# Per-token cross-attention followed by a top-2 mixture-of-experts feed-forward

A Trainium2 kernel in raw Bass, and a series of changes to it. Each change is traced through the code, then its result is given.

The kernel handles 16 tiles of 128 tokens: layer norm, a 16-by-16 attention per token, a second layer norm, top-2 routing over 8 experts, and the expert products on 39 row tiles. In the attention part every compute engine runs the same `STEADY` steps, and `tile_at` and `group_at` give each block of a step its own lag. Queries go to `q_bank(b)`, which alternates between `bank[1]` and `bank[5]`; score halves are transposed into `bank[2]`, copied to `scoresT` and turned back into `bank[3]`. Pool scatters token rows to `routed` by indirect transfers, and the expert loop loads them through 18 `xs` slots and sends results to `expert_out`. All ordering between engines is by counting semaphores such as `q_psum`, `qk_ready`, `sT_psum` and `y_sent`.

## The inputs

The reference program's inputs, by name, type and shape:

~~~text
x: float32 [16, 128, 128]
ctx_1024: float32 [16, 128, 128]
L0_xattn_Wq: float32 [8, 64]
L0_xattn_bq: float32 [64]
L0_xattn_Wk: float32 [8, 64]
L0_xattn_bk: float32 [64]
L0_xattn_Wv: float32 [8, 64]
L0_xattn_bv: float32 [64]
L0_xattn_Wo: float32 [1024, 128]
L0_xattn_bo: float32 [128]
L0_ffn_router_w: float32 [128, 8]
L0_ffn_wv: float32 [8, 128, 512]
L0_ffn_sv: float32 [8, 1, 512]
L0_ffn_w: float32 [8, 128, 512]
L0_ffn_s: float32 [8, 1, 512]
L0_ffn_w1: float32 [8, 512, 128]
L0_ffn_s1: float32 [8, 1, 128]
~~~

## The kernel

This version passes the check below. Parts that the changes do not touch are left out, as marked.

~~~python
import math
from contextlib import ExitStack
import concourse.bass as bass
from concourse import mybir
ALU = mybir.AluOpType
ACT = mybir.ActivationFunctionType
AX_X = mybir.AxisListType.X
F32 = mybir.dt.float32
I32 = mybir.dt.int32
U32 = mybir.dt.uint32
P = 128
NT = 16
G = 4
NG = NT // G
H = 16
HD = 8
DK = 64
E = 8
F = 512
FC = F // P
TOP = 2
ROWW = P + 2
TOKENS = NT * P
REGION = TOKENS + P
TILES = (TOP * TOKENS + E * (P - 1)) // P
SPARE = TOP * G
assert SPARE >= TILES - TOP * TOKENS // P
EARLY_G = NG // 2
EARLY = -(-(TOP * TOKENS * EARLY_G // NG - E * (P - 1)) // P)
MID_G = NG - 1
MID = -(-(TOP * TOKENS * MID_G // NG - E * (P - 1)) // P)
MIDDLE = MID - EARLY
LEFT = TILES - MID
DONE = (NT - 4, NT - 2, NT)
LEVELS = len(DONE)
COVER = [(TOP * TOKENS * t // NT + E * (P - 1)) // P for t in DONE[:-1]]
KEPT = 3
SENT = TILES - KEPT
OWNERS = 27
LAST = NT - DONE[-2]
assert COVER[-1] <= SENT and LAST * TOP == G
assert REGION % P == 0
ROWS = E * REGION + SPARE * P
NOWHERE = 1 << 20
XB = 18
EPS = 1e-5
SCALE = DK ** -0.5
def xattn_moe_kernel(nc, x, ctx, Wq, bq, Wk, bk, Wv, bv, Wo, bo, router_w, wv, sv, w, s, w1, s1, out):
    stack = ExitStack()
    with stack:
        def sb(name, shape, dt=F32):
            return stack.enter_context(nc.sbuf_tensor(name, shape, dt))
        def sem(name):
            return stack.enter_context(nc.semaphore(name))
        bank = [stack.enter_context(nc.psum_tensor(f"bank{i}", [P, 512], F32)) for i in range(8)]
# ... lines 56 to 68 left out
        routed = nc.dram_tensor("routed", [ROWS, ROWW], F32, kind="Internal").ap()
        expert_out = nc.dram_tensor("expert_out", [TOP * TOKENS, P], F32, kind="Internal").ap()
# ... lines 71 to 105 left out
        rstd = sb("rstd", [P, NT])
        shift = sb("shift", [P, NT])
        vtmp = sb("vtmp", [P, NT])
        xn = sb("xn", [P, 2, P])
        xnT = sb("xnT", [P, G, P])
        qk = sb("qk", [P, 2, HD, H * H])
        neg_max = sb("neg_max", [P, 2, H])
        scoresT = sb("scoresT", [P, 2, P])
        shifted = sb("shifted", [P, 2, H, H])
        probs = sb("probs", [P, 2, H, H])
        rowsum = sb("rowsum", [P, 2, H])
        rowinv = sb("rowinv", [P, 2, H])
        pv = sb("pv", [P, 2, H, H, HD])
# ... lines 119 to 130 left out
        xn2 = sb("xn2", [P, G, P])
        xn2T = sb("xn2T", [P, G, P])
        top8 = sb("top8", [P, G, E])
        order = sb("order", [P, G, E], U32)
        r2 = sb("r2", [P, G, E + TOP])
        r3 = sb("r3", [P, G, E + TOP])
        pick = sb("pick", [P, TOP, G, E])
        picked_of = [sb(f"picked{b}", [P, E, G + 1]) for b in range(2)]
        runs = sb("runs", [P, E, G + 1])
        slot_of = sb("slot_of", [P, TOP, G, E])
        pos_of = [sb(f"pos{b}", [P, TOP, G], I32) for b in range(3)]
        over = sb("over", [P, E, NT])
        n_tiles = sb("n_tiles", [P, E])
# ... lines 144 to 202 left out
        setup_pe, setup_dve, setup_step = sem("setup_pe"), sem("setup_dve"), sem("setup_step")
        ln1_mv, ln1_rstd, ln1_shift = sem("ln1_mv"), sem("ln1_rstd"), sem("ln1_shift")
        ln1_eps, ln1_centre = sem("ln1_eps"), sem("ln1_centre")
        ln1_stats = sem("ln1_stats")
        ctx_turned = sem("ctx_turned")
        xn_ready, xnT_psum, xnT_ready = sem("xn_ready"), sem("xnT_psum"), sem("xnT_ready")
        q_psum, qk_ready = sem("q_psum"), sem("qk_ready")
        sT_psum, sT_ready = sem("sT_psum"), sem("sT_ready")
        s_psum, max_ready, s_shifted = sem("s_psum"), sem("max_ready"), sem("s_shifted")
        p_ready, sum_ready, inv_ready, p_normed = (sem(n) for n in ("p_ready", "sum_ready", "inv_ready", "p_normed"))
        pv_pool, pv_dve = sem("pv_pool"), sem("pv_dve")
        zT_psum, zT_ready, o_psum, x2_ready = (sem(n) for n in ("zT_psum", "zT_ready", "o_psum", "x2_ready"))
        sv_ready, bias_psum = sem("sv_ready"), sem("bias_psum")
# ... lines 216 to 219 left out
        xn2_ready, carry_ready, meta_ready = sem("xn2_ready"), sem("carry_ready"), sem("meta_ready")
        rows_ready, xn2T_psum, xn2T_ready, logits_psum = (
            sem(n) for n in ("rows_ready", "xn2T_psum", "xn2T_ready", "logits_psum"))
        logits_shifted, logits_exp, picked_ready, gates_ready, rank_psum, pos_ready = (
            sem(n) for n in ("logits_shifted", "logits_exp", "picked_ready", "gates_ready", "rank_psum", "pos_ready"))
        route_step = sem("route_step")
        scattered = [[sem(f"scattered{g}_{b}") for b in range(2)] for g in range(NG)]
        counts_psum, counts_read, table_step, early_ready, mid_ready, table_ready, spared = (
            sem(n) for n in ("counts_psum", "counts_read", "table_step", "early_ready", "mid_ready", "table_ready", "spared"))
        pool_table, left_ready = sem("pool_table"), sem("left_ready")
        prefilled = [sem(f"prefilled{g}") for g in range(NG)]
        xs_loaded = [sem(f"xs_loaded{b}") for b in range(XB)]
        y_sent = [sem(f"y_sent{b}") for b in range(XB)]
# ... lines 233 to 235 left out
        act_ready, hid_ready, y_psum, yo_ready = (sem(n) for n in ("act_ready", "hid_ready", "y_psum", "yo_ready"))
        CHUNKS = [(0, 4), (4, 4), (8, 4), (12, 2), (14, 2)]
        AFTER = (0, 0, 0, 1, 2)
        assert all(t0 + many <= DONE[a] for (t0, many), a in zip(CHUNKS, AFTER)) and CHUNKS[-1][0] == DONE[-2]
        got_rows = [sem(f"got_rows{n}") for n in range(len(CHUNKS))]
        pair_sum, fin_ready, stored = sem("pair_sum"), sem("fin_ready"), sem("stored")
        cleared, tokens_set, token_step, whose_ready, kept_psum = (
            sem(n) for n in ("cleared", "tokens_set", "token_step", "whose_ready", "kept_psum"))
        POOL_SET, EPS_SET = 17, 8
        SHARES = {3: 4, 6: 8, 7: 6, 10: 8, 11: 6}
        assert sum(SHARES.values()) == E * FC
        AHEAD = 2
        POOL_KEYS = 11
        NORM, LOGITS, PLACES = 6, 7, 8
        EARLY_TABLE = EARLY_G * G + 3
        POOL_TILES = NT - 2
        def sends(n):
            return {9: 2, 10: 3, 11: 5, 12: G * TOP} if n < EARLY_G - 1 else {9: 2, 11: G * TOP}
        def tile_at(g, j, lag):
            t = g * G + (AHEAD + j - lag)
            if isinstance(t, int) and not 0 <= t < NT:
                return None
            return t, (AHEAD + j - lag) % 2
        def quarter_of(j, lag):
            return (AHEAD + j - lag) % G
        def q_bank(b):
            return bank[1 + 4 * b]
        def group_at(g, j, lag):
            if (AHEAD + j - lag) % G:
                return None
            n = g + (AHEAD + j - lag) // G
            return None if isinstance(n, int) and not 0 <= n < NG else (n,)
        def picked_at(n):
            return picked_of[n % 2][:, :, 1:].rearrange("p e t -> p t e")
        def carry_at(n):
            return picked_of[n % 2][:, :, 0]
        def set_of(n):
            return (0, 1, 0, 2)[n]
        def second_on(t):
            return not isinstance(t, int) or t >= 2
        def first_on(t):
            return not isinstance(t, int) or t >= 1
        STEADY = range(-G, NT - AHEAD)
        def got_of(t0, many):
            return got[t0 // G][:, t0 % G * TOP * P:(t0 % G + many) * TOP * P].rearrange("p (t n) -> p t n", t=many)
        def values(eng, t, b, g0, g1):
            many = g1 - g0
            keys = ctx_sb[:, t, :].rearrange("p (g i) -> p g i", g=H)
# ... lines 284 to 286 left out
        def landed(eng, n):
            for half in scattered[n]:
                eng.wait_ge(half, 16 * G * TOP // 2)
        full = (TILES - 3) // XB
        assert TILES - 3 == full * XB
        def ffn_steps(eng, ffn, first, between=None, late=None):
            for k in range(first, XB):
                ffn(0, k)
                if between and k in between:
                    between[k]()
            if full - bool(late) > 1:
                with eng.Fori(1, full - bool(late)) as i:
                    for k in range(XB):
                        ffn(i, k)
            for t in range((full - 1) * XB if late else full * XB, full * XB + 2):
                ffn(t // XB, t % XB)
                for piece in (late or {}).get(1 + t, ()):
                    piece()
        def y_bank(t, c):
            return bank[5] if isinstance(t, int) and t == 1 else bank[5 + c % 2]
# ... lines 307 to 313 left out
        def uses(i, c):
            return i + (c // XB + 1)
        def experts_of(eng, table, at, many):
            table(eng.tensor_tensor_scan(tile_end[:, :], ones[:, 0:E], n_tiles[:, :], 0.0, ALU.mult, ALU.add))
            table(eng.tensor_tensor(passed[:, 0:many, :], tile_no[:, 0:many, :],
# ... lines 319 to 321 left out
            table(eng.tensor_scalar(s_off[:, at], tile_e[:, at], float(E - 1), float(P), ALU.min, ALU.mult))
        def jumps_of(eng, table, at, many):
            table(eng.tensor_tensor(jumps[:, 0:many, :], passed[:, 0:many, :],
                                    jump[:, :].unsqueeze(1).to_broadcast([P, many, E]), ALU.mult))
            table(eng.tensor_reduce(tile_row[:, at], jumps[:, 0:many, :], AX_X, ALU.add))
        def pair_of(n):
            t0, many = CHUNKS[n]
            first = t0 % G * P
            part = fin[:, t0 // G, first:first + many * P].rearrange("p (t d) -> p t d", t=many)
            return got_of(t0, many).rearrange("p t (k d) -> p t k d", k=TOP), part, x_sb[:, t0:t0 + many, :]
        twice = lambda w: w.unsqueeze(1).to_broadcast([w.shape[0], 2, DK])
        SMALL = ((q9[0:HD, :], Wq), (k9[0:HD, :], Wk), (q9[HD:HD + 1, :], bq.unsqueeze(0)),
                 (v9[0:HD, :].rearrange("p (a v) -> p a v", a=2), twice(Wv)), (k9[HD:HD + 1, :], bk.unsqueeze(0)),
                 (v9[HD:HD + 1, :].rearrange("p (a v) -> p a v", a=2), twice(bv.unsqueeze(0))))
        out_rows = out.rearrange("t p d -> p t d")
        with nc.Block() as block:
            @block.sync
            def _(sp):
# ... lines 340 to 358 left out
                def load(i, c):
                    if not (isinstance(i, int) and i == 0):
                        sp.wait_ge(y_sent[c], 16 * i)
                    r0 = sp.value_load(row_off[0:1, bass.ds(i * XB + c, 1)], min_val=0, max_val=ROWS - P)
                    sp.dma_start(xs[:, c, :], routed[bass.ds(r0, P), :]).then_inc(xs_loaded[c], 16)
                blocks = routed[0:E * REGION, :].rearrange("(e q) w -> e q w", e=E)
                for n in range(NG):
                    rows = blocks[:, n * G * P:(n + 1) * G * P, :].rearrange("e (p r) w -> p e (r w)", p=P)
                    sp.dma_start(rows, pad_rows[:, :, :].rearrange("p r w -> p (r w)").unsqueeze(1).to_broadcast([P, E, G * ROWW])).then_inc(
                        prefilled[n], 16)
                kept_rows = expert_out[TOP * P * DONE[-2]:, :].rearrange("(p r) d -> p r d", p=P)
# ... lines 370 to 407 left out
            def _(pool):
# ... lines 409 to 441 left out
                def spare_tile(n):
                    r0 = E * REGION + n * P
                    pool.dma_start(routed[r0:r0 + P, :], pad_rows[:, 0, :]).then_inc(spared, 16)
                for g in range(NG):
# ... lines 446 to 458 left out
                    pool.tensor_tensor(shift[:, at], ones[:, at], vtmp[:, at], ALU.subtract).then_inc(ln1_shift, 1)
                def second_rstd(n, first=0, end=G, done=None):
                    done = n + 1 if done is None else done
                    at, of = slice(n * G + first, n * G + end), slice(first, end)
# ... lines 463 to 465 left out
                    pool.tensor_tensor(vtmp2[:, of], mv2[:, at, 1], eps[:, of], ALU.add).then_inc(eps2_ready, 1)
                    pool.wait_ge(eps2_ready, done)
                    pool.tensor_tensor(rstd2[:, of], vtmp2[:, of], minus_half[:, of], ALU.pow).then_inc(rstd2_ready, 1)
                    pool.wait_ge(rstd2_ready, done)
                    pool.wait_ge(centre2_ready, done)
                    pool.tensor_tensor(shift2[:, of], centre2[:, of], rstd2[:, of], ALU.mult).then_inc(shift2_ready, 1)
                def step(g, j):
                    if a := group_at(g, j, NORM):
                        second_rstd(a[0])
                    a = tile_at(g, j, 1)
                    if a and a[0] < POOL_TILES:
                        t, b = a
                        if t % G == 0:
                            pool.wait_ge(ld_ctx[t // G], 16)
                        pool.wait_ge(p_normed, t + 1)
                        if second_on(t):
                            pool.wait_ge(zT_psum, t - 1)
                        values(pool, t, b, 0, POOL_KEYS).then_inc(pv_pool, 1)
                    for lag in range(PLACES + 1, PLACES + 1 + G):
                        if a := group_at(g, j, lag):
                            to_send = sends(a[0])
                            if lag in to_send:
                                scatters(a[0], max([0] + [to_send[m] for m in to_send if m < lag]), to_send[lag])
                def scatters(n, first, end):
                    if first == 0:
                        pool.wait_ge(prefilled[n], 16)
                        pool.wait_ge(rows_ready, (n + 2) * TOP)
                        pool.wait_ge(meta_ready, (n + 1) * 2)
                        pool.wait_ge(pos_ready, n + 2)
                    rows, pos = rows_of[set_of(n)], pos_of[set_of(n)]
                    for m in range(first, end):
                        if n == EARLY_G and m and m % 2 == 0:
                            for half in scattered[n]:
                                pool.wait_ge(half, 16 * (m // 2))
                        if n >= MID_G and m >= 2:
                            pool.wait_ge(scattered[n][m % 2], 16 * (m // 2))
                        pool.indirect_dma_start(
                            out=routed[:, :],
                            out_offset=bass.IndirectOffsetOnAxis(ap=pos[:, m % TOP, m // TOP:m // TOP + 1], axis=0),
                            in_=rows[:, m // TOP, m % TOP, :], in_offset=None,
                            bounds_check=last_row).then_inc(scattered[n][m % 2], 16)
                done = [0]
                def table(ins):
                    done[0] += 1
                    ins.then_inc(pool_table, 1)
                    pool.wait_ge(pool_table, done[0])
                def left_table(after_mid):
                    pool.wait_ge(mid_ready if after_mid else early_ready, 1)
                    most = float(MIDDLE if after_mid else EARLY)
                    table(pool.tensor_scalar(early_end[:, 1:], tile_end[:, :], most, None, ALU.min))
                    if after_mid:
                        table(pool.tensor_tensor(early[:, 0:E], early[:, 0:E], early_end[:, 1:], ALU.add))
                        table(pool.tensor_tensor(early[:, 0:E], early[:, 0:E], early_end[:, 0:E], ALU.subtract))
                    else:
                        table(pool.tensor_tensor(early[:, 0:E], early_end[:, 1:], early_end[:, 0:E], ALU.subtract))
                        table(pool.tensor_scalar(jump_left[:, :], early[:, 1:E + 1], float(P), float(REGION), ALU.mult, ALU.add))
                    pool.tensor_scalar(left_no[:, :], tile_no[:, 0:LEFT, 0], early[:, 0:1], None,
                                       ALU.add).then_inc(left_ready, 1)
                for t in STEADY:
                    step(t // G, t % G)
                left_table(False)
                scatters(NG - 2, 0, 2)
                second_rstd(NG - 1, 0, G - 1, NG)
                scatters(NG - 2, 2, 4)
                second_rstd(NG - 1, G - 1, G, NG + 1)
                scatters(NG - 2, 4, 6)
                left_table(True)
                scatters(NG - 2, 6, G * TOP)
                scatters(NG - 1, 0, G * TOP)
                def owners(n):
                    c = (SENT + n) % XB
                    pool.wait_ge(xs_loaded[c], 16 * ((SENT + n) // XB + 1))
                    pool.tensor_copy(kept_dest[:, n:n + 1], xs_i[:, c, P:P + 1]).then_inc(token_step, 1)
                    pool.wait_ge(token_step, 2 * n + 1)
                    if n:
                        pool.wait_ge(whose_ready, n)
                    pool.tensor_scalar(not_before[:, :], token_rows[:, :], kept_dest[:, n:n + 1], 0.0,
                                       ALU.subtract, ALU.is_le).then_inc(token_step, 1)
                    pool.wait_ge(token_step, 2 * n + 2)
                    pool.tensor_tensor(whose[:, n, :], not_before[:, 0:LAST * P], not_before[:, 1:],
                                       ALU.subtract).then_inc(whose_ready, 1)
                pool.wait_ge(cleared, 16)
                pool.wait_ge(tokens_set, 1)
                for t in range(SENT):
                    pool.wait_ge(yo_ready, t + 1)
                    if t >= 2:
                        pool.wait_ge(y_sent[(t - 2) % XB], 16 * ((t - 2) // XB + 1))
                    pool.indirect_dma_start(
                        out=expert_out[:, :],
                        out_offset=bass.IndirectOffsetOnAxis(ap=xs_i[:, t % XB, P:P + 1], axis=0),
                        in_=yo[:, t % XB, :], in_offset=None,
                        bounds_check=last_dest, oob_is_err=False).then_inc(y_sent[t % XB], 16)
                    if 0 <= t - OWNERS < KEPT:
                        owners(t - OWNERS)
            @block.scalar
            def _(act):
                act.sem_inc(xn2T_ready, 1)
                act.sem_inc(rows_ready, TOP)
                for to, frm in SMALL[0::2]:
                    act.dma_start(to, frm).then_inc(ld_small, 16)
                act.wait_ge(pool_set, EPS_SET)
                nc.scalar.activation(pause_act[:, :], eps[:, 0:1], ACT.Identity)
                act.dma_start(wo_sb[:, :, :], Wo.rearrange("(c p) n -> p c n", p=P)).then_inc(ld_wo, 16)
                act.dma_start(out_bias[HD:HD + 1, :], bo.unsqueeze(0)).then_inc(ld_bo, 16)
                act.dma_start(sv_rows[:, :], sv.rearrange("e a (c p) -> (e a c) p", p=P)).then_inc(ld_sv, 16)
                act.dma_start(router[:, :], router_w).then_inc(ld_router, 16)
                def turn(g):
                    at = slice(g * G, g * G + G)
                    act.wait_ge(ld_ctx[g], 16)
                    nc.scalar.copy(ctx_ig[:, at, :, :],
                                   ctx_sb[:, at, :].rearrange("p t (h i) -> p t i h", h=H)).then_inc(ctx_turned, 1)
                def load_gelu():
                    nc.scalar.activation(pause_act[:, :], eps[:, 0:1], ACT.Gelu_apprx_tanh)
                def step(g, j):
                    if a := tile_at(g, j, 1):
                        exponentials(a[0])
                    if a := tile_at(g, j, 3):
                        residual(a[0])
                        second_mean(a[0])
                        second_squares(a[0])
                    if a := group_at(g, j, LOGITS):
                        normed(a[0], G // 2)
                    if a := tile_at(g, j, 0):
                        t, b = a
                        act.wait_ge(sT_psum, t + 1)
                        if first_on(t):
                            act.wait_ge(s_psum, t)
                        nc.scalar.copy(scoresT[:, :, :].rearrange("p c t -> p (c t)"),
                                       bank[2][:, 0:2 * P]).then_inc(sT_ready, 1)
                    for n, turns in enumerate(((-1, 0), (-1, 3), (0, 0), (0, 1))):
                        if (g, j) == turns:
                            turn(n)
                    if a := group_at(g, j, LOGITS):
                        turned(a[0])
                    if a := group_at(g, j, PLACES):
                        logits_exponentials(a[0])
                        rows_but_gates(a[0])
                    if a := tile_at(g, j, -2):
                        t, b = a
                        act.wait_ge(xnT_psum, t + 1)
                        if t >= G:
                            act.wait_ge(s_psum, t - (G - 1))
                        nc.scalar.copy(xnT[:, quarter_of(j, -2), :], bank[0][:, 0:P]).then_inc(xnT_ready, 1)
                    if g * G + j in SHARES:
                        value_scales(g * G + j)
                    if a := group_at(g, j, NORM):
                        normed(a[0], 0, G // 2)
                    if a := tile_at(g, j, 2):
                        z_turned(a[0])
                    if a := tile_at(g, j, -3):
                        first_normed(a[0])
                    if a := group_at(g, j, PLACES):
                        gates_in(a[0])
                def value_scales(now):
                    if now == min(SHARES):
                        act.wait_ge(ld_w1, 16)
                        act.wait_ge(sv_ready, 1)
                    first = sum(SHARES[n] for n in SHARES if n < now)
                    for c in range(first, first + SHARES[now]):
                        chunk = w1_sb[:, c * P:c * P + P]
                        nc.scalar.activation(chunk, chunk, ACT.Copy, scale=sv_col[:, c:c + 1]).then_inc(w1_scaled, 1)
# ... lines 627 to 633 left out
                def z_turned(t):
# ... lines 635 to 638 left out
                    if second_on(t):
                        act.wait_ge(o_psum, t - 1)
                    nc.scalar.copy(zT[:, t % 2, :], bank[4][:, 0:P]).then_inc(zT_ready, 1)
                def residual(t):
                    act.wait_ge(o_psum, t + 1)
# ... lines 644 to 653 left out
                def gates_in(n):
                    rows, gates = rows_of[set_of(n)], gates_of[set_of(n)]
                    act.wait_ge(gates_ready, n + 1)
                    nc.scalar.copy(rows[:, :, :, P + 1], gates[:, :, :]).then_inc(meta_ready, 1)
# ... lines 658 to 663 left out
                def normed(n, first=0, end=G, done=None):
                    act.wait_ge(shift2_ready, n + 1 if done is None else done)
                    act.wait_ge(rows_ready, (n + 1) * TOP)
                    act.wait_ge(xn2T_psum, n + 1)
                    for m in range(first, end):
                        t = n * G + m
                        nc.scalar.activation(xn2[:, m, :], x_sb[:, t, :], ACT.Identity, scale=rstd2[:, m:m + 1],
                                             bias=shift2[:, m:m + 1]).then_inc(xn2_ready, 1)
                def turned(n):
                    act.wait_ge(xn2T_psum, n + 2)
                    act.wait_ge(logits_psum, n + 1)
                    nc.scalar.copy(xn2T[:, :, :].rearrange("p t n -> p (t n)"), bank[6][:, :]).then_inc(xn2T_ready, 1)
                def rows_but_gates(n):
                    act.wait_ge(xn2_ready, n * G + G)
                    rows = rows_of[set_of(n)]
                    rows_i = rows[:, :, :, :].bitcast(I32)
                    if n == 2:
                        landed(act, 0)
                    for k in range(TOP):
                        nc.scalar.copy(rows[:, :, k, 0:P], xn2[:, :, :]).then_inc(rows_ready, 1)
                    nc.scalar.copy(rows_i[:, :, :, P], dest[:, bass.ds(n * G, G), :]).then_inc(meta_ready, 1)
                def logits_exponentials(n):
                    act.wait_ge(logits_shifted, n + 1)
                    nc.scalar.activation(r3[:, :, :], r2[:, :, :], ACT.Exp).then_inc(logits_exp, 1)
                def value_weights(t, c):
                    if isinstance(t, int) and t == 0:
                        act.wait_ge(early_ready, 1)
                        act.wait_ge(ld_wv, 16)
                    if isinstance(t, int) and t == EARLY:
                        act.wait_ge(mid_ready, 1)
                    if isinstance(t, int) and t == MID:
                        act.wait_ge(table_ready, 1)
                    at = act.value_load(w_off[0:1, bass.ds(t, 1)], min_val=0, max_val=(E - 1) * F)
                    if second_on(t):
                        act.wait_ge(val_psum, t - 1)
                    nc.scalar.copy(v_tile[:, c % 2, :], v_sb[:, bass.ds(at, F)]).then_inc(v_tile_ready, 1)
                def rows_turned(t, c):
                    act.wait_ge(xsT_psum, t + 1)
                    nc.scalar.copy(xsT[:, c % 2, :], bank[0][:, 0:P]).then_inc(xsT_ready, 1)
                def gelu(t, c):
                    act.wait_ge(gate_psum, t + 1)
                    if second_on(t):
                        act.wait_ge(hid_ready, t - 1)
                    nc.scalar.activation(act_sb[:, c % 2, :], bank[1 + c % 2][:, :],
                                         ACT.Gelu_apprx_tanh).then_inc(act_ready, 1)
# ... lines 709 to 744 left out
                gelu(2, 2)
                normed(NG - 1, G - 1, G, NG + 1)
                rows_turned(4, 4)
                turned(NG - 1)
                value_weights(4, 4)
                gelu(3, 3)
                logits_exponentials(NG - 1)
                load_gelu()
                rows_turned(5, 5)
                value_weights(5, 5)
                gelu(4, 4)
                rows_but_gates(NG - 1)
                rows_turned(6, 6)
                value_weights(6, 6)
                gelu(5, 5)
                gates_in(NG - 1)
                ffn_steps(act, ffn, 4)
                for n, (t0, many) in enumerate(CHUNKS[:-1]):
                    act.wait_ge(fin_ready, n + 1)
                    act.dma_start(out_rows[:, t0:t0 + many, :], x_sb[:, t0:t0 + many, :]).then_inc(stored, 16)
            @block.tensor
            def _(pe):
                pe.sem_inc(logits_psum, 1)
                pe.sem_inc(xn2T_psum, 1)
                def keep_warm(many, at=bank[7]):
                    for _ in range(many):
                        nc.tensor.matmul(at[:, 0:P], ident[:, :], ident[:, :], start=True, stop=True)
                pe.wait_ge(pool_set, 2)
                keep_warm(9)
                pe.wait_ge(ld_small, 16 * len(SMALL))
                nc.tensor.transpose(bank[0][0:DK, 0:HD + 1], q9[:, :], ident[0:HD + 1, 0:HD + 1])
                nc.tensor.transpose(bank[0][0:DK, 16:17 + HD], k9[:, :], ident[0:HD + 1, 0:HD + 1])
                nc.tensor.transpose(bank[0][:, 32:33 + HD], v9[:, :], ident[0:HD + 1, 0:HD + 1]).then_inc(setup_pe, 1)
                keep_warm(6)
                pe.wait_ge(setup_dve, 1)
                nc.tensor.matmul(bank[1][:, 0:HD + 1], qT_rep[:, :, :].rearrange("p h i -> p (h i)"), kT[:, :],
                                 start=True, stop=True)
                nc.tensor.matmul(bank[1][:, 16:17 + HD], bq_rep[:, :], kT[:, :], start=True, stop=True).then_inc(setup_pe, 1)
                keep_warm(4)
                pe.wait_ge(setup_dve, 2)
                def value_product():
                    pe.wait_ge(ld_sv, 16)
                    nc.tensor.transpose(bank[6][:, 0:E * FC], sv_rows[:, :], ident[0:E * FC, 0:E * FC])
                    pe.wait_ge(ld_wo, 16)
                    many = 2 * HD + 1
                    for c in range(HD):
                        mm = nc.tensor.matmul(bank[4][:, c * many:(c + 1) * many], wo_sb[:, c, :], wv2[:, :],
                                              start=True, stop=True)
                    mm.then_inc(setup_pe, 1)
                def value_turned():
                    pe.wait_ge(setup_dve, 4)
                    nc.tensor.transpose(bank[7][:, 0:P], o_projT[:, :], ident[:, :])
                    nc.tensor.transpose(bank[7][0:HD, P:2 * P], out_biasT[:, :], ident[:, :]).then_inc(setup_pe, 1)
                def step(g, j):
                    t_now = g * G + j
                    if a := tile_at(g, j, -1):
                        t, b = a
                        pe.wait_ge(xnT_ready, t + 1)
                        if second_on(t):
                            pe.wait_ge(qk_ready, t - 1)
                        elif t == 0:
                            pe.wait_ge(setup_dve, 3)
                        nc.tensor.matmul(q_bank(b)[:, 0:P], xnT[:, quarter_of(j, -1), :],
                                         q_proj[:, 0:HD, :].rearrange("p i h -> p (i h)"),
                                         start=True, stop=True).then_inc(q_psum, 1)
                    if isinstance(g, int) and (g, j) == (-1, AHEAD):
                        value_product()
                    if a := tile_at(g, j, -2):
                        t, b = a
                        pe.wait_ge(xn_ready, t + 1)
                        if first_on(t):
                            pe.wait_ge(xnT_ready, t)
                        nc.tensor.transpose(bank[0][:, 0:P], xn[:, b, :], ident[:, :]).then_inc(xnT_psum, 1)
                        if isinstance(t, int) and t < 2:
                            keep_warm(2)
                    if a := tile_at(g, j, 0):
                        t, b = a
                        if first_on(t):
                            pe.wait_ge(sT_ready, t)
                        pe.wait_ge(qk_ready, t + 1)
                        for c in range(2):
                            part = bank[2][:, c * P:(c + 1) * P]
                            for i in range(HD):
                                mm = nc.tensor.matmul(part, qk[:, b, i, c * P:(c + 1) * P], ident[:, :],
                                                      start=(i == 0), stop=(i == HD - 1), is_transpose=True)
                        mm.then_inc(sT_psum, 1)
                    if a := group_at(g, j, LOGITS):
                        second_turn(a[0])
                    if a := tile_at(g, j, 0):
                        t, b = a
                        if first_on(t):
                            pe.wait_ge(s_shifted, t)
                        nc.tensor.matmul(bank[3][:, 0:H * H], xnT[:, quarter_of(j, 0), :],
                                         q_proj[:, HD, :].unsqueeze(2).to_broadcast([P, H, H]), start=True, stop=False)
                    if a := group_at(g, j, PLACES):
                        places(a[0])
                    if a := tile_at(g, j, 2):
                        value_sum(a[0])
                    if a := tile_at(g, j, 0):
                        t, b = a
                        pe.wait_ge(sT_ready, t + 1)
                        for c in range(2):
                            mm = nc.tensor.matmul(bank[3][:, c * P:(c + 1) * P], scoresT[:, c, :], ident[:, :],
                                                  start=False, stop=(c == 1), is_transpose=True)
                        mm.then_inc(s_psum, 1)
                    if a := group_at(g, j, LOGITS):
                        router_product(a[0])
                    if a := tile_at(g, j, 2):
                        output_sum(a[0])
                    if t_now == EARLY_TABLE:
# ... lines 855 to 859 left out
                def value_sum(t):
                    if not first_on(t):
                        pe.wait_ge(sv_ready, 1)
                        pe.wait_ge(ld_bo, 16)
                        nc.tensor.matmul(bank[6][:, 64:65], out_bias[:, :], ones[0:HD + 1, 0:1],
                                         start=True, stop=True).then_inc(bias_psum, 1)
                    pe.wait_ge(pv_dve, t + 1)
                    if t < POOL_TILES:
# ... lines 868 to 870 left out
                    for key in range(H):
                        if t == NT - 1 and key == H // 2:
                            pe.wait_ge(pv_dve, NT + 1)
                        mm = nc.tensor.matmul(bank[4][:, 0:P], pv[:, t % 2, key, :, :].rearrange("p h i -> p (h i)"), ident[:, :],
                                              start=(key == 0), stop=(key == H - 1), is_transpose=True)
                    mm.then_inc(zT_psum, 1)
                def output_sum(t):
                    pe.wait_ge(zT_ready, t + 1)
                    o = bank[4][:, P:2 * P]
                    nc.tensor.matmul(o, zT[:, t % 2, :], o_proj[:, :], start=True, stop=False)
                    nc.tensor.matmul(o, bias_col[:, :].to_broadcast([P, P]), ident[:, :], start=False, stop=False,
                                     is_transpose=True)
                    nc.tensor.matmul(o, ident[:, :], x_sb[:, t, :], start=False, stop=True).then_inc(o_psum, 1)
                def second_turn(n):
                    pe.wait_ge(xn2T_ready, n + 1)
                    for m in range(G):
                        pe.wait_ge(xn2_ready, n * G + (m + 1))
                        mm = nc.tensor.transpose(bank[6][:, m * P:m * P + P], xn2[:, m, :], ident[:, :])
                    mm.then_inc(xn2T_psum, 1)
                def router_product(n):
                    pe.wait_ge(xn2T_ready, n + 2)
                    pe.wait_ge(pos_ready, n + 1)
                    if n >= EARLY_G:
                        pe.wait_ge(counts_read, n - EARLY_G + 1)
                    for m in range(G):
                        mm = nc.tensor.matmul(bank[7][:, m * E:m * E + E], xn2T[:, m, :], router[:, :],
                                              start=True, stop=True)
                    mm.then_inc(logits_psum, 1)
                def places(n):
                    pe.wait_ge(picked_ready, n + 1)
                    rank = bank[7][:, 64:64 + G * E]
                    nc.tensor.matmul(rank, before[:, :], picked_at(n), start=True, stop=False)
                    nc.tensor.matmul(rank, ones[:, :], runs[:, :, 0:G].rearrange("p e t -> p t e"),
                                     start=False, stop=True).then_inc(rank_psum, 1)
# ... lines 905 to 996 left out
                for n in range(KEPT):
                    pe.wait_ge(whose_ready, n + 1)
                    pe.wait_ge(yo_ready, SENT + n + 1)
                    for m in range(LAST):
                        mm = nc.tensor.matmul(bank[7][:, m * P:m * P + P], whose[:, n, m * P:m * P + P], yo[:, (SENT + n) % XB, :],
                                              start=False, stop=(n == KEPT - 1 and m == LAST - 1))
                mm.then_inc(kept_psum, 1)
            @block.vector
            def _(dve):
                v = nc.vector
                chain = [0]
                def small(ins):
                    chain[0] += 1
                    ins.then_inc(setup_step, 1)
                    dve.wait_ge(setup_step, chain[0])
                dve.sem_inc(pos_ready, 1)
                small(v.memset(wv2[:, :], 0.0))
                small(v.memset(keep[:, :, :], 1.0))
                small(v.memset(keep[:, :, 0], 0.0))
                small(v.memset(early_end[:, 0:1], 0.0))
                small(v.memset(early[:, E:], 0.0))
                small(v.memset(next_region[:, :, :], float(REGION)))
                small(v.memset(next_region[:, 0:LEVELS - 1, E - 1:], -float((E - 1) * REGION)))
# ... lines 1020 to 1044 left out
                v.scalar_tensor_tensor(q_proj[:, :, :], bank[1][:, 16:17 + HD].unsqueeze(2).to_broadcast([P, HD + 1, H]),
                                       SCALE / P, q_proj[:, :, :], ALU.mult, ALU.add).then_inc(setup_dve, 1)
                for n in range(1, 2):
                    statistics(n)
# ... lines 1049 to 1059 left out
                CHAIN = 15
# ... lines 1061 to 1114 left out
                def wide(x):
                    return x.unsqueeze(2).to_broadcast
# ... lines 1117 to 1167 left out
                def table(ins):
                    tab[0] += 1
                    ins.then_inc(table_step, 1)
                    dve.wait_ge(table_step, tab[0])
# ... lines 1172 to 1200 left out
                def levels(x):
                    return x.rearrange("p (a e) -> p a e", a=LEVELS)
# ... lines 1203 to 1250 left out
                def gated(t, c):
# ... lines 1252 to 1255 left out
                    v.scalar_tensor_tensor(yo[:, c % XB, :], y_bank(t, c)[:, 0:P], xs[:, c % XB, P + 1:P + 2],
                                           s1_sb[:, bass.ds(off, P)], ALU.mult, ALU.mult).then_inc(yo_ready, 1)
                def ffn(i, k):
                    if a := ffn_tile(i, k, 2, (2,)):
                        gate_weights(*a[:2])
# ... lines 1261 to 1283 left out
                gated(1, 1)
                gate_weights(4, 4)
                hidden(3, 3)
                maxima(NG - 1)
                gated(2, 2)
                gate_weights(5, 5)
                ranked(NG - 1)
                gate_weights(6, 6)
                hidden(4, 4)
                gated(3, 3)
                positions(NG - 1)
                hidden(5, 5)
                gated(4, 4)
                def add_pairs(n):
                    two, part, _ = pair_of(n)
                    dve.wait_ge(got_rows[n], 16)
                    v.tensor_tensor(part, two[:, :, 0, :], two[:, :, 1, :], ALU.add).then_inc(pair_sum, 1)
                def add_rows(n):
                    _, part, at = pair_of(n)
                    dve.wait_ge(pair_sum, n + 1)
                    v.tensor_tensor(at, at, part, ALU.add).then_inc(fin_ready, 1)
                FINAL = {33: (lambda: add_pairs(0),), 34: (lambda: add_rows(0),), 35: (lambda: add_pairs(1),),
                         36: (lambda: add_rows(1), lambda: add_pairs(2)), 37: (lambda: add_rows(2),)}
                ffn_steps(dve, ffn, 4, {6: late_ends, 7: late_tiles, 8: late_passed, 9: late_experts, 10: late_offsets, 11: late_rows}, late=FINAL)
                add_pairs(3)
                add_rows(3)
                add_pairs(4)
                _, part, at = pair_of(4)
                dve.wait_ge(pair_sum, len(CHUNKS))
                dve.wait_ge(kept_psum, 1)
                v.tensor_tensor(at, part, bank[7][:, 0:LAST * P].rearrange("p (t d) -> p t d", t=LAST), ALU.add).then_inc(fin_ready, 1)
_INS = ['x', 'ctx_1024', 'L0_xattn_Wq', 'L0_xattn_bq', 'L0_xattn_Wk', 'L0_xattn_bk', 'L0_xattn_Wv', 'L0_xattn_bv',
        'L0_xattn_Wo', 'L0_xattn_bo', 'L0_ffn_router_w', 'L0_ffn_wv', 'L0_ffn_sv', 'L0_ffn_w', 'L0_ffn_s',
        'L0_ffn_w1', 'L0_ffn_s1']
_OUTS = [((16, 128, 128), 'float32')]
def kernel(**inputs):
# ... lines 1320 to 1325 left out
    for name in _INS:
        a = _np.ascontiguousarray(inputs[name])
        arrays[f"in_{name}_dram"] = a
        args.append(nc.dram_tensor(f"in_{name}_dram", a.shape, _mybir.dt.from_np(a.dtype), kind="ExternalInput").ap())
    for i, (shape, dtype) in enumerate(_OUTS):
        dt = _mybir.dt.from_np(_np.dtype(dtype))
        args.append(nc.dram_tensor(f"out_{i}_dram", shape, dt, kind="ExternalOutput").ap())
# ... lines 1333 to 1337 left out
~~~

## The check

Each version is built for the chip and then run in the instruction-level simulator with its race detector on. The run must end, and the outputs must be finite and agree with the reference within bounds. A version can fail by a data race (a PSUM bank conflict among them), a semaphore race, a deadlock, NaN or inf, wrong values, a read of memory that it has not written, or a refusal by the build. The simulator fills memory that was never written with NaN and refuses most reads of bytes that still belong to an earlier tile.

## Change 1, to the kernel above

~~~diff
--- before.py
+++ after.py
@@ -494,11 +494,9 @@
                         pool.wait_ge(pos_ready, n + 2)
                     rows, pos = rows_of[set_of(n)], pos_of[set_of(n)]
                     for m in range(first, end):
-                        if n == EARLY_G and m and m % 2 == 0:
+                        if n >= EARLY_G and m and m % 2 == 0:
                             for half in scattered[n]:
                                 pool.wait_ge(half, 16 * (m // 2))
-                        if n >= MID_G and m >= 2:
-                            pool.wait_ge(scattered[n][m % 2], 16 * (m // 2))
                         pool.indirect_dma_start(
                             out=routed[:, :],
                             out_offset=bass.IndirectOffsetOnAxis(ap=pos[:, m % TOP, m // TOP:m // TOP + 1], axis=0),
~~~

The change makes `scatters` wait, for every group from `EARLY_G` on and before each even `m` above zero, on both semaphores of `scattered[n]`, and drops the per-parity wait for groups from `MID_G`. Two things are to be checked: whether each semaphore of `scattered[n]` has at most one scatter in flight, and whether every awaited count `16 * (m // 2)` is reached by scatters already issued.

`NG` is 4, so `EARLY_G` is 2 and `MID_G` is 3, and the line concerns groups 2 and 3 with `G * TOP` = 8 scatters each. Scatter m adds 16 to `scattered[n][m % 2]`. Before trips 2, 4 and 6 each half has received one, two and three scatters, and the waits there ask both halves for 16, 32 and 48. Trips m and m + 1 then go out on different halves. The Trainium skill's page "DMA: Bandwidth & Descriptors" warns that two transfers in flight on one semaphore can fill a count early; here no half carries two.

The dropped line asked, at an odd m, for `16 * (m // 2)` on half 1. That is the value already awaited at m - 1, and nothing is added to half 1 in between. Group 2 is called from 0, 2, 4 and 6, so no call begins on an odd trip; group 3 is one call from 0.

Each awaited count belongs to scatters that Pool issued on earlier trips. Each half ends at 64, which is the `16 * G * TOP // 2` of `landed`.

Verdict: it passes the check.

Result: the version passed the check.

## Change 2, to the kernel above

~~~diff
--- before.py
+++ after.py
@@ -109,6 +109,7 @@
         xn = sb("xn", [P, 2, P])
         xnT = sb("xnT", [P, G, P])
         qk = sb("qk", [P, 2, HD, H * H])
+        key_bias = sb("key_bias", [P, H * H])
         neg_max = sb("neg_max", [P, 2, H])
         scoresT = sb("scoresT", [P, 2, P])
         shifted = sb("shifted", [P, 2, H, H])
@@ -206,7 +207,7 @@
         ln1_stats = sem("ln1_stats")
         ctx_turned = sem("ctx_turned")
         xn_ready, xnT_psum, xnT_ready = sem("xn_ready"), sem("xnT_psum"), sem("xnT_ready")
-        q_psum, qk_ready = sem("q_psum"), sem("qk_ready")
+        q_psum, qk_ready, bias_ready = sem("q_psum"), sem("qk_ready"), sem("bias_ready")
         sT_psum, sT_ready = sem("sT_psum"), sem("sT_ready")
         s_psum, max_ready, s_shifted = sem("s_psum"), sem("max_ready"), sem("s_shifted")
         p_ready, sum_ready, inv_ready, p_normed = (sem(n) for n in ("p_ready", "sum_ready", "inv_ready", "p_normed"))
@@ -604,8 +605,13 @@
                         t, b = a
                         act.wait_ge(xnT_psum, t + 1)
                         if t >= G:
-                            act.wait_ge(s_psum, t - (G - 1))
+                            act.wait_ge(q_psum, t - (G - 1))
                         nc.scalar.copy(xnT[:, quarter_of(j, -2), :], bank[0][:, 0:P]).then_inc(xnT_ready, 1)
+                    if a := tile_at(g, j, -1):
+                        t, b = a
+                        act.wait_ge(q_psum, t + 1)
+                        nc.scalar.copy(key_bias[:, :].rearrange("p (h g) -> p h g", h=H),
+                                       q_bank(b)[:, P:P + H].unsqueeze(2).to_broadcast([P, H, H])).then_inc(bias_ready, 1)
                     if g * G + j in SHARES:
                         value_scales(g * G + j)
                     if a := group_at(g, j, NORM):
@@ -804,8 +810,8 @@
                             pe.wait_ge(qk_ready, t - 1)
                         elif t == 0:
                             pe.wait_ge(setup_dve, 3)
-                        nc.tensor.matmul(q_bank(b)[:, 0:P], xnT[:, quarter_of(j, -1), :],
-                                         q_proj[:, 0:HD, :].rearrange("p i h -> p (i h)"),
+                        nc.tensor.matmul(q_bank(b)[:, 0:P + H], xnT[:, quarter_of(j, -1), :],
+                                         q_proj[:, :, :].rearrange("p i h -> p (i h)"),
                                          start=True, stop=True).then_inc(q_psum, 1)
                     if isinstance(g, int) and (g, j) == (-1, AHEAD):
                         value_product()
@@ -821,21 +827,18 @@
                         t, b = a
                         if first_on(t):
                             pe.wait_ge(sT_ready, t)
+                        pe.wait_ge(bias_ready, t + 1)
                         pe.wait_ge(qk_ready, t + 1)
                         for c in range(2):
                             part = bank[2][:, c * P:(c + 1) * P]
+                            nc.tensor.matmul(part, key_bias[:, c * P:(c + 1) * P], ident[:, :],
+                                             start=True, stop=False, is_transpose=True)
                             for i in range(HD):
                                 mm = nc.tensor.matmul(part, qk[:, b, i, c * P:(c + 1) * P], ident[:, :],
-                                                      start=(i == 0), stop=(i == HD - 1), is_transpose=True)
+                                                      start=False, stop=(i == HD - 1), is_transpose=True)
                         mm.then_inc(sT_psum, 1)
                     if a := group_at(g, j, LOGITS):
                         second_turn(a[0])
-                    if a := tile_at(g, j, 0):
-                        t, b = a
-                        if first_on(t):
-                            pe.wait_ge(s_shifted, t)
-                        nc.tensor.matmul(bank[3][:, 0:H * H], xnT[:, quarter_of(j, 0), :],
-                                         q_proj[:, HD, :].unsqueeze(2).to_broadcast([P, H, H]), start=True, stop=False)
                     if a := group_at(g, j, PLACES):
                         places(a[0])
                     if a := tile_at(g, j, 2):
@@ -843,9 +846,11 @@
                     if a := tile_at(g, j, 0):
                         t, b = a
                         pe.wait_ge(sT_ready, t + 1)
+                        if first_on(t):
+                            pe.wait_ge(s_shifted, t)
                         for c in range(2):
                             mm = nc.tensor.matmul(bank[3][:, c * P:(c + 1) * P], scoresT[:, c, :], ident[:, :],
-                                                  start=False, stop=(c == 1), is_transpose=True)
+                                                  start=True, stop=True, is_transpose=True)
                         mm.then_inc(s_psum, 1)
                     if a := group_at(g, j, LOGITS):
                         router_product(a[0])
~~~

The change computes the bias columns in the query matmul, copies them to `key_bias` on the scalar engine, and adds them in `bank[2]` instead of `bank[3]`. Two things are to be checked: whether the scalar engine's read of `q_bank(b)` is kept apart from the vector engine's accesses to that bank, and whether `key_bias` keeps one tile's values until the tensor engine has read them.

The query matmul raises `q_psum`. Pool cannot read PSUM and the scalar engine's `step` forms no `qk`, so it is the vector engine, in lines left out, that forms `qk` from `q_bank(b)`. Its read lies between `q_psum` t + 1 and `qk_ready` t + 1, since the tensor engine overwrites the bank behind `pe.wait_ge(qk_ready, t - 1)`. The new scalar copy waits only on `act.wait_ge(q_psum, t + 1)`. Earlier in that step the lag 0 block handles tile t - 1, and its `sT_psum` wait brings `qk_ready` no further than t. For tile 0, at g = -1 and j = 1, lag 0 gives tile -1 and there is no such wait.

One increment of `q_psum` therefore releases both readers on `bank[1]`, over all 128 partitions. The Trainium skill's page "PSUM — Partial Sum Buffer" counts two engines on one bank and quadrant as a collision, reads against reads and disjoint columns included, and colliding reads can return wrong data.

`key_bias` itself is kept: its copy for tile t + 1 follows the scalar wait for `sT_psum` t + 1, which the tensor engine raises after both reads. The two unordered reads of `q_bank(b)` remain.

Verdict: it fails with a data race.

Result: the version failed with a data race.

~~~text
PsumBankConflict: PSUM bank conflict (core 0): Activation READ(bank1) and the earlier DVE READ(bank1) both use PSUM bank 1, partitions 0-31, and nothing orders them: the earlier instruction is DVE instruction #33 and engine Activation is only synchronized with DVE instructions through #24. Two engines may not access one 2048-byte PSUM bank within the same 32-partition quadrant at the same time, reads included and whether or not their bytes overlap (here partitions 0-127 on DVE and 0-127 on Activation): the bank is one single-ported RAM per partition and the hardware does not arbitrate. On trn2 the NEFF runs to completion and NRT reports TRAINIUM_NC_ERROR_TYPE_PSUM_COLLISION (NRT_EXEC_COMPLETED_WITH_ERR, code 1004), a colliding read can return corrupted data and a colliding Activation or DVE write is mostly dropped; measured for every pairing of a PE write, an Activation read or write and a DVE read or write in one block, clean across quadrants and across banks. Order the two with a semaphore wait, or put them on different banks. (neuron-cc's scheduler fences such pairs, in a pass concourse does not run; Tile serializes the accesses to each PSUM bank.)
[cut]
~~~

## Change 3, to the kernel above

~~~diff
--- before.py
+++ after.py
@@ -109,6 +109,7 @@
         xn = sb("xn", [P, 2, P])
         xnT = sb("xnT", [P, G, P])
         qk = sb("qk", [P, 2, HD, H * H])
+        key_bias = sb("key_bias", [P, H * H])
         neg_max = sb("neg_max", [P, 2, H])
         scoresT = sb("scoresT", [P, 2, P])
         shifted = sb("shifted", [P, 2, H, H])
@@ -206,7 +207,7 @@
         ln1_stats = sem("ln1_stats")
         ctx_turned = sem("ctx_turned")
         xn_ready, xnT_psum, xnT_ready = sem("xn_ready"), sem("xnT_psum"), sem("xnT_ready")
-        q_psum, qk_ready = sem("q_psum"), sem("qk_ready")
+        q_psum, qk_ready, bias_ready = sem("q_psum"), sem("qk_ready"), sem("bias_ready")
         sT_psum, sT_ready = sem("sT_psum"), sem("sT_ready")
         s_psum, max_ready, s_shifted = sem("s_psum"), sem("max_ready"), sem("s_shifted")
         p_ready, sum_ready, inv_ready, p_normed = (sem(n) for n in ("p_ready", "sum_ready", "inv_ready", "p_normed"))
@@ -587,6 +588,9 @@
                         normed(a[0], G // 2)
                     if a := tile_at(g, j, 0):
                         t, b = a
+                        act.wait_ge(qk_ready, t + 1)
+                        nc.scalar.copy(key_bias[:, :].rearrange("p (h g) -> p h g", h=H),
+                                       q_bank(b)[:, P:P + H].unsqueeze(2).to_broadcast([P, H, H])).then_inc(bias_ready, 1)
                         act.wait_ge(sT_psum, t + 1)
                         if first_on(t):
                             act.wait_ge(s_psum, t)
@@ -604,7 +608,7 @@
                         t, b = a
                         act.wait_ge(xnT_psum, t + 1)
                         if t >= G:
-                            act.wait_ge(s_psum, t - (G - 1))
+                            act.wait_ge(q_psum, t - (G - 1))
                         nc.scalar.copy(xnT[:, quarter_of(j, -2), :], bank[0][:, 0:P]).then_inc(xnT_ready, 1)
                     if g * G + j in SHARES:
                         value_scales(g * G + j)
@@ -804,8 +808,8 @@
                             pe.wait_ge(qk_ready, t - 1)
                         elif t == 0:
                             pe.wait_ge(setup_dve, 3)
-                        nc.tensor.matmul(q_bank(b)[:, 0:P], xnT[:, quarter_of(j, -1), :],
-                                         q_proj[:, 0:HD, :].rearrange("p i h -> p (i h)"),
+                        nc.tensor.matmul(q_bank(b)[:, 0:P + H], xnT[:, quarter_of(j, -1), :],
+                                         q_proj[:, :, :].rearrange("p i h -> p (i h)"),
                                          start=True, stop=True).then_inc(q_psum, 1)
                     if isinstance(g, int) and (g, j) == (-1, AHEAD):
                         value_product()
@@ -830,12 +834,6 @@
                         mm.then_inc(sT_psum, 1)
                     if a := group_at(g, j, LOGITS):
                         second_turn(a[0])
-                    if a := tile_at(g, j, 0):
-                        t, b = a
-                        if first_on(t):
-                            pe.wait_ge(s_shifted, t)
-                        nc.tensor.matmul(bank[3][:, 0:H * H], xnT[:, quarter_of(j, 0), :],
-                                         q_proj[:, HD, :].unsqueeze(2).to_broadcast([P, H, H]), start=True, stop=False)
                     if a := group_at(g, j, PLACES):
                         places(a[0])
                     if a := tile_at(g, j, 2):
@@ -843,9 +841,11 @@
                     if a := tile_at(g, j, 0):
                         t, b = a
                         pe.wait_ge(sT_ready, t + 1)
+                        if first_on(t):
+                            pe.wait_ge(s_shifted, t)
                         for c in range(2):
                             mm = nc.tensor.matmul(bank[3][:, c * P:(c + 1) * P], scoresT[:, c, :], ident[:, :],
-                                                  start=False, stop=(c == 1), is_transpose=True)
+                                                  start=True, stop=True, is_transpose=True)
                         mm.then_inc(s_psum, 1)
                     if a := group_at(g, j, LOGITS):
                         router_product(a[0])
~~~

The change removes the bias matmul into `bank[3]`, widens the query matmul by `H` columns, and has the scalar engine copy those columns to `key_bias` after `qk_ready`. Two things are to be checked: whether the scores in `bank[3]` hold every term the softmax result depends on, and whether the copy out of `q_bank(b)` finishes before the tensor engine next writes that bank.

The removed matmul added `q_proj[:, HD, :]` through `unsqueeze(2).to_broadcast([P, H, H])`, so for a query h it put one number on all 16 keys. That column comes from the `bk` row of `k9`; the key-dependent part, `q_proj[:, 0:HD, :]`, still goes through `qk`. `neg_max` and `rowsum` hold one value per row of `H` keys, and softmax over a row is unchanged by a constant on that row. `key_bias` has no reader, so the scores lose that term, but the softmax result does not change. Both transposes into `bank[3]` now use `start=True` on disjoint columns, behind the `s_shifted` wait.

The widened matmul writes 9 × 16 = 144 columns, and the copy reads 128 to 143 after `qk_ready` t + 1. The tensor engine next writes that bank for tile t + 2, one step later. Before that it has passed `pe.wait_ge(sT_ready, t + 1)`, raised by the `scoresT` copy that follows the `key_bias` copy on the scalar engine's strict FIFO queue.

With the `bank[3]` matmul gone, an `xnT` quarter is last read by the query matmul, which `q_psum` at t - 3 covers.

Verdict: it passes the check.

Result: the version passed the check.

## Change 4, on top of change 3

~~~diff
--- before.py
+++ after.py
@@ -825,12 +825,17 @@
                         t, b = a
                         if first_on(t):
                             pe.wait_ge(sT_ready, t)
+                        pe.wait_ge(bias_ready, t + 1)
                         pe.wait_ge(qk_ready, t + 1)
                         for c in range(2):
                             part = bank[2][:, c * P:(c + 1) * P]
                             for i in range(HD):
-                                mm = nc.tensor.matmul(part, qk[:, b, i, c * P:(c + 1) * P], ident[:, :],
-                                                      start=(i == 0), stop=(i == HD - 1), is_transpose=True)
+                                nc.tensor.matmul(part, qk[:, b, i, c * P:(c + 1) * P], ident[:, :],
+                                                 start=(i == 0), stop=False, is_transpose=True)
+                            if c == 0:
+                                pe.wait_ge(bias_ready, t + 1)
+                            mm = nc.tensor.matmul(part, key_bias[:, c * P:(c + 1) * P], ident[:, :],
+                                                  start=False, stop=True, is_transpose=True)
                         mm.then_inc(sT_psum, 1)
                     if a := group_at(g, j, LOGITS):
                         second_turn(a[0])
~~~

The change adds `key_bias` to the scores as a closing transpose into each half of `bank[2]`, with waits on `bias_ready` before the tile's transposes and before that read. Two things are to be checked: whether the scalar engine can always reach `bias_ready` `t + 1` while the tensor engine waits there, and whether `key_bias` stays unchanged until both halves have been read.

The copy that raises `bias_ready` heads the scalar engine's lag 0 block, behind `act.wait_ge(qk_ready, t + 1)` and ahead of `act.wait_ge(sT_psum, t + 1)`. The tensor engine waits for the same `qk_ready` count here, on a query matmul that it issued one step earlier. Ahead of the copy stand `exponentials` of tile t - 1, whose `s_psum` was raised a step before, and `residual` of tile t - 3, whose `o_psum` count comes from `output_sum` a step before. `normed` asks for `xn2T_psum` n + 1, which is the initial 1 plus n earlier turns. None of these needs the tensor engine to be past its wait.

`mm` is now the closing transpose, and the one with c = 1 raises `sT_psum`. Matmuls complete in program order, as the Trainium skill's page "TensorE: Matmul & The Clock Gate" states, so that count follows both reads of `key_bias`. The copy for tile t + 1 comes a step later, after the scalar wait for `sT_psum` t + 1.

Each closing fp32 transpose has `start=False` on columns its own half has just written, so it adds to them.

Verdict: it passes the check.

Result: the version passed the check.

## Change 5, on top of change 1

~~~diff
--- before.py
+++ after.py
@@ -34,9 +34,8 @@
 DONE = (NT - 4, NT - 2, NT)
 LEVELS = len(DONE)
 COVER = [(TOP * TOKENS * t // NT + E * (P - 1)) // P for t in DONE[:-1]]
-KEPT = 3
+KEPT = 2
 SENT = TILES - KEPT
-OWNERS = 27
 LAST = NT - DONE[-2]
 assert COVER[-1] <= SENT and LAST * TOP == G
 assert REGION % P == 0
@@ -134,6 +133,7 @@
         order = sb("order", [P, G, E], U32)
         r2 = sb("r2", [P, G, E + TOP])
         r3 = sb("r3", [P, G, E + TOP])
+        euler = sb("euler", [P, G, E + TOP])
         pick = sb("pick", [P, TOP, G, E])
         picked_of = [sb(f"picked{b}", [P, E, G + 1]) for b in range(2)]
         runs = sb("runs", [P, E, G + 1])
@@ -223,6 +223,7 @@
         logits_shifted, logits_exp, picked_ready, gates_ready, rank_psum, pos_ready = (
             sem(n) for n in ("logits_shifted", "logits_exp", "picked_ready", "gates_ready", "rank_psum", "pos_ready"))
         route_step = sem("route_step")
+        euler_set = sem("euler_set")
         scattered = [[sem(f"scattered{g}_{b}") for b in range(2)] for g in range(NG)]
         counts_psum, counts_read, table_step, early_ready, mid_ready, table_ready, spared = (
             sem(n) for n in ("counts_psum", "counts_read", "table_step", "early_ready", "mid_ready", "table_ready", "spared"))
@@ -239,6 +240,7 @@
         assert all(t0 + many <= DONE[a] for (t0, many), a in zip(CHUNKS, AFTER)) and CHUNKS[-1][0] == DONE[-2]
         got_rows = [sem(f"got_rows{n}") for n in range(len(CHUNKS))]
         pair_sum, fin_ready, stored = sem("pair_sum"), sem("fin_ready"), sem("stored")
+        pool_sum = sem("pool_sum")
         cleared, tokens_set, token_step, whose_ready, kept_psum = (
             sem(n) for n in ("cleared", "tokens_set", "token_step", "whose_ready", "kept_psum"))
         POOL_SET, EPS_SET = 17, 8
@@ -329,6 +331,10 @@
             first = t0 % G * P
             part = fin[:, t0 // G, first:first + many * P].rearrange("p (t d) -> p t d", t=many)
             return got_of(t0, many).rearrange("p t (k d) -> p t k d", k=TOP), part, x_sb[:, t0:t0 + many, :]
+        def pairs_of(eng, n, done):
+            two, part, _ = pair_of(n)
+            eng.wait_ge(got_rows[n], 16)
+            eng.tensor_tensor(part, two[:, :, 0, :], two[:, :, 1, :], ALU.add).then_inc(done, 1)
         twice = lambda w: w.unsqueeze(1).to_broadcast([w.shape[0], 2, DK])
         SMALL = ((q9[0:HD, :], Wq), (k9[0:HD, :], Wk), (q9[HD:HD + 1, :], bq.unsqueeze(0)),
                  (v9[0:HD, :].rearrange("p (a v) -> p a v", a=2), twice(Wv)), (k9[HD:HD + 1, :], bk.unsqueeze(0)),
@@ -519,6 +525,10 @@
                         table(pool.tensor_scalar(jump_left[:, :], early[:, 1:E + 1], float(P), float(REGION), ALU.mult, ALU.add))
                     pool.tensor_scalar(left_no[:, :], tile_no[:, 0:LEFT, 0], early[:, 0:1], None,
                                        ALU.add).then_inc(left_ready, 1)
+                def last_exponentials():
+                    pool.wait_ge(euler_set, 1)
+                    pool.wait_ge(logits_shifted, NG)
+                    pool.tensor_tensor(r3[:, :, :], euler[:, :, :], r2[:, :, :], ALU.pow).then_inc(logits_exp, 1)
                 for t in STEADY:
                     step(t // G, t % G)
                 left_table(False)
@@ -529,6 +539,7 @@
                 scatters(NG - 2, 4, 6)
                 left_table(True)
                 scatters(NG - 2, 6, G * TOP)
+                last_exponentials()
                 scatters(NG - 1, 0, G * TOP)
                 def owners(n):
                     c = (SENT + n) % XB
@@ -546,15 +557,18 @@
                 pool.wait_ge(tokens_set, 1)
                 for t in range(SENT):
                     pool.wait_ge(yo_ready, t + 1)
-                    if t >= 2:
-                        pool.wait_ge(y_sent[(t - 2) % XB], 16 * ((t - 2) // XB + 1))
+                    if t % 2:
+                        pool.wait_ge(y_sent[(t - 1) % XB], 16 * ((t - 1) // XB + 1))
                     pool.indirect_dma_start(
                         out=expert_out[:, :],
                         out_offset=bass.IndirectOffsetOnAxis(ap=xs_i[:, t % XB, P:P + 1], axis=0),
                         in_=yo[:, t % XB, :], in_offset=None,
                         bounds_check=last_dest, oob_is_err=False).then_inc(y_sent[t % XB], 16)
-                    if 0 <= t - OWNERS < KEPT:
-                        owners(t - OWNERS)
+                    if t == COVER[0] + 1:
+                        for n in range(KEPT):
+                            owners(n)
+                for n in range(3, len(CHUNKS)):
+                    pairs_of(pool, n, pool_sum)
             @block.scalar
             def _(act):
                 act.sem_inc(xn2T_ready, 1)
@@ -746,17 +760,14 @@
                 turned(NG - 1)
                 value_weights(4, 4)
                 gelu(3, 3)
-                logits_exponentials(NG - 1)
-                load_gelu()
                 rows_turned(5, 5)
                 value_weights(5, 5)
+                rows_but_gates(NG - 1)
                 gelu(4, 4)
-                rows_but_gates(NG - 1)
                 rows_turned(6, 6)
                 value_weights(6, 6)
                 gelu(5, 5)
-                gates_in(NG - 1)
-                ffn_steps(act, ffn, 4)
+                ffn_steps(act, ffn, 4, {4: lambda: gates_in(NG - 1)})
                 for n, (t0, many) in enumerate(CHUNKS[:-1]):
                     act.wait_ge(fin_ready, n + 1)
                     act.dma_start(out_rows[:, t0:t0 + many, :], x_sb[:, t0:t0 + many, :]).then_inc(stored, 16)
@@ -1008,6 +1019,7 @@
                     ins.then_inc(setup_step, 1)
                     dve.wait_ge(setup_step, chain[0])
                 dve.sem_inc(pos_ready, 1)
+                v.memset(euler[:, :, :], math.e).then_inc(euler_set, 1)
                 small(v.memset(wv2[:, :], 0.0))
                 small(v.memset(keep[:, :, :], 1.0))
                 small(v.memset(keep[:, :, 0], 0.0))
~~~

The change keeps two tiles back instead of three, moves the last group's exponentials to the Pool engine, adds a `pairs_of` there for the last two chunks, and thins the `y_sent` waits. Two things are to be checked: whether the `y_sent` waits still bound the sends in flight as needed, and whether Pool's writes to `fin` are ordered against the vector engine's `add_pairs` and `add_rows`.

Before an odd t, Pool waits for send t - 1 at `16 * ((t - 1) // XB + 1)`, the count that send itself completes on its slot. Odd sends are not awaited in this loop, but a slot comes round only after 18 tiles, and `sp.wait_ge(y_sent[c], 16 * i)` still stands before its `xs` rows are reloaded. The thinned waits are reachable, and slot reuse stays guarded.

`pairs_of(pool, n, pool_sum)` runs for n = 3 and 4 and writes `part`. For chunk 3, tiles 12 and 13, that is columns 0 to 255 of `fin[:, 3]`. The vector engine still calls `add_pairs(3)` and `add_pairs(4)`, which write the same `part` after the same `got_rows[n]` at 16. Pool raises `pool_sum`, and no printed line waits on it; the vector engine's own `pair_sum` says nothing about Pool.

Once `got_rows[3]` reaches 16, both engines may write those 256 columns, and `add_rows(3)` reads them with Pool's write unordered. Both adds take the same rows in fp32, so the stored sums may well agree; the race detector's ordering rule is what is broken.

Verdict: it fails with a data race.

Result: the version failed with a data race.

~~~text
RaceCondition: Single-core race (core 0)
WRITE(qk) without proper synchronization with prior op WRITE(qk) which is Pool instruction #166, but this WRITE is only synchronized with Pool instructions through #160.
Prior Instruction I-1080 :  PL TensorTensor wait:S[got_rows3]>=16 out=[dt.float32@qk_set+3072:[[4096, 128], [1, 256]]] in=[dt.float32@pv_set+3072:[[4096, 128], [256, 2], [1, 128]], dt.float32@pv_set+3200:[[4096, 128], [256, 2], [1, 128]]] op=AluOpType.add  update:S[pool_sum]++1
Current Instruction I-7368 : DVE TensorTensor wait:S[got_rows3]>=16 out=[dt.float32@qk_set+3072:[[4096, 128], [1, 256]]] in=[dt.float32@pv_set+3072:[[4096, 128], [256, 2], [1, 128]], dt.float32@pv_set+3200:[[4096, 128], [256, 2], [1, 128]]] op=AluOpType.add  update:S[pair_sum]++1
~~~

## Change 6, on top of change 4

~~~diff
--- before.py
+++ after.py
@@ -808,8 +808,8 @@
                             pe.wait_ge(qk_ready, t - 1)
                         elif t == 0:
                             pe.wait_ge(setup_dve, 3)
-                        nc.tensor.matmul(q_bank(b)[:, 0:P + H], xnT[:, quarter_of(j, -1), :],
-                                         q_proj[:, :, :].rearrange("p i h -> p (i h)"),
+                        nc.tensor.matmul(q_bank(b)[:, 0:P], xnT[:, quarter_of(j, -1), :],
+                                         q_proj[:, 0:HD, :].rearrange("p i h -> p (i h)"),
                                          start=True, stop=True).then_inc(q_psum, 1)
                     if isinstance(g, int) and (g, j) == (-1, AHEAD):
                         value_product()
@@ -825,7 +825,6 @@
                         t, b = a
                         if first_on(t):
                             pe.wait_ge(sT_ready, t)
-                        pe.wait_ge(bias_ready, t + 1)
                         pe.wait_ge(qk_ready, t + 1)
                         for c in range(2):
                             part = bank[2][:, c * P:(c + 1) * P]
~~~

The change narrows the query matmul back to the first `P` columns of `q_bank(b)` and removes the earlier of the two `bias_ready` waits on the tensor engine. Two things are to be checked: whether the columns `P:P + H` that the scalar engine copies to `key_bias` hold the tile's bias, and whether the wait under `c == 0` precedes every read of `key_bias`.

The narrowed matmul writes `q_bank(b)[:, 0:P]`, that is `HD` × `H` = 128 columns, from `q_proj[:, 0:HD, :]`. The scalar copy is untouched and reads `q_bank(b)[:, P:P + H]`, columns 128 to 143. For tile 0 the bank is `bank[1]`. The printed setup writes to it cover `bank[1][:, 0:HD + 1]`, columns 0 to 8, and `bank[1][:, 16:17 + HD]`, columns 16 to 24. The expert loop, whose `gelu` reads `bank[1 + c % 2]`, comes after the attention steps.

No printed write reaches columns 128 to 143 before tile 0's copy. `act.wait_ge(qk_ready, t + 1)` is met all the same, since `qk` needs only the first 128 columns, and the copy then reads PSUM that this kernel has not written. On a chip those columns hold whatever was left there, and `key_bias` would carry it into the scores.

The second place holds. The wait under `c == 0` precedes the first transpose that reads `key_bias`, and the one with c = 1 is later in the same tensor program. The fault is the missing write alone.

Verdict: it reads memory that it has not written, or goes out of bounds.

Result: the version read memory that it had not written, or went out of bounds.

~~~text
RuntimeError: Attempt to read data for psum tensor bank1 (id: 2) accessed memory that's uninitialized
~~~

## Change 7, on top of change 4

~~~diff
--- before.py
+++ after.py
@@ -608,7 +608,7 @@
                         t, b = a
                         act.wait_ge(xnT_psum, t + 1)
                         if t >= G:
-                            act.wait_ge(q_psum, t - (G - 1))
+                            act.wait_ge(s_psum, t - (G - 1))
                         nc.scalar.copy(xnT[:, quarter_of(j, -2), :], bank[0][:, 0:P]).then_inc(xnT_ready, 1)
                     if g * G + j in SHARES:
                         value_scales(g * G + j)
@@ -825,7 +825,6 @@
                         t, b = a
                         if first_on(t):
                             pe.wait_ge(sT_ready, t)
-                        pe.wait_ge(bias_ready, t + 1)
                         pe.wait_ge(qk_ready, t + 1)
                         for c in range(2):
                             part = bank[2][:, c * P:(c + 1) * P]
~~~

The change makes the scalar engine's reuse of an `xnT` quarter wait on `s_psum` instead of `q_psum`, and removes the earlier of the tensor engine's two `bias_ready` waits. Two things are to be checked: whether the wait under `c == 0` orders both reads of `key_bias` after its copy, and whether `s_psum` at `t - (G - 1)` is reachable there and covers the quarter's last read.

For tile t the tensor engine issues eight `qk` transposes, then, under `c == 0`, `pe.wait_ge(bias_ready, t + 1)`, then the first transpose that reads `key_bias`. The read with c = 1 is later in the same program, so this single wait stands ahead of both. The eight transposes before it read `qk`, covered by `qk_ready`, and the constant `ident`, and write `bank[2]`, covered by `sT_ready`. The scalar copy waits on `qk_ready` t + 1 and not on `sT_psum` of this tile, so it does not need the half-built scores.

The reuse of an `xnT` quarter for tile t happens in a step whose lag 0 tile is t - 2. Earlier in that step the scalar engine has passed `act.wait_ge(s_psum, t)` with that tile, a count of t - 2. The new wait asks for t - 3, already reached.

The quarter held tile t - 4, whose only reader is its query matmul. The tensor engine issues the transposes that raise `s_psum` to t - 3 after that matmul and completes matmuls in program order, so the read is over before the quarter is overwritten.

Verdict: it passes the check.

Result: the version passed the check.
